# A change to a kernel

A Trainium2 kernel in raw Bass. Each change is traced through the code before it is run; then its result is given, and at the end why.

## The inputs

From the reference program:

~~~python
kernel_name = 'mk_lm_tower_d2_tok_ids256_r4_a52c7a'
~~~

The reference program's inputs, by name, type and shape:

~~~text
x: int32 [16, 256]
L0_tok_emb: float32 [64, 128]
L0_tok_pos: float32 [8, 128]
L0_tok_lw1: float32 [128, 256]
L0_tok_lb1: float32 [256]
L0_tok_lw2: float32 [256, 128]
L0_tok_lb2: float32 [128]
L0_tok_lln_g: float32 [128]
L0_tok_lln_b: float32 [128]
L0_tok_pool_w: float32 [128, 128]
L0_tok_pool_b: float32 [128]
L0_tok_msg_w1: float32 [256, 128]
L0_tok_msg_b1: float32 [128]
L0_tok_msg_w2: float32 [128, 128]
L0_tok_msg_b2: float32 [128]
L0_tok_upd_w1: float32 [256, 128]
L0_tok_upd_b1: float32 [128]
L0_tok_upd_w2: float32 [128, 128]
L0_tok_upd_b2: float32 [128]
L0_tok_mln_g: float32 [128]
L0_tok_mln_b: float32 [128]
L0_tok_bc_w: float32 [128, 128]
L0_tok_bc_b: float32 [128]
L0_tok_fln_g: float32 [128]
L0_tok_fln_b: float32 [128]
L0_tok_head_w: float32 [128, 64]
L0_attn_in_W: float32 [128, 64]
L0_attn_in_b: float32 [128]
L0_attn_A_W: float32 [2, 128, 128]
L0_attn_B_W: float32 [2, 128, 128]
L0_attn_B_b: float32 [2, 128]
L0_attn_C_W: float32 [2, 128, 128]
L0_attn_C_b: float32 [2, 128]
L0_attn_D_W: float32 [2, 128, 128]
L0_attn_D_b: float32 [2, 128]
L0_attn_ln_w: float32 [2, 128]
L0_attn_ln_b: float32 [2, 128]
L0_attn_out_W: float32 [64, 128]
L0_attn_out_b: float32 [64]
L0_ffn_gate_w: float32 [64, 8]
L0_ffn_gate_b: float32 [8]
L0_ffn_w1: float32 [8, 64, 256]
L0_ffn_b1: float32 [8, 256]
L0_ffn_w2: float32 [8, 256, 64]
L0_ffn_b2: float32 [8, 64]
L1_attn_Wq: float32 [64, 64]
L1_attn_Wk: float32 [64, 64]
L1_attn_Wv: float32 [64, 64]
L1_attn_Wo: float32 [64, 64]
L1_ffn_gamma: float32 [64]
L1_ffn_beta: float32 [64]
L1_ffn_Wr: float32 [64, 8]
L1_ffn_br: float32 [8]
L1_ffn_W1: float32 [8, 64, 128]
L1_ffn_b1: float32 [8, 128]
L1_ffn_W2: float32 [8, 128, 64]
L1_ffn_b2: float32 [8, 64]
~~~

## The kernel

This version passes the check below. Parts that the changes do not touch are left out, as marked.

~~~python
from contextlib import ExitStack
import numpy as np
# ... lines 3 to 8 stand in the diff
ACT = mybir.ActivationFunctionType
AX = mybir.AxisListType
P = 128
ROWS, STEPS = 16, 256
VOCAB, CHUNK, DIM = 64, 8, 128
HID, MODEL = 128, 64
NCHUNK = STEPS // CHUNK
NCV = NCHUNK * ROWS
WINDOW, ROUNDS = 4, 3
PAIRS = CHUNK // 2
TILES = ROWS * STEPS // P
HALVES = STEPS // P
# ... lines 21 to 26 stand in the diff
FRONT = {}
RNN = {}
VEC = {}
HALF = {}
ROW = {}
def _columns(table, parts):
    at = 0
    for name, width in parts:
        table[name] = (at, at + width)
        at += width
    return at
N_FRONT = _columns(FRONT, [("ident", P), ("lw1", 2 * DIM), ("lw2", 2 * DIM), ("pool", DIM), ("msg_self", DIM),
                           ("msg_nbr", DIM), ("msg_w2T", DIM), ("upd_self", DIM), ("upd_agg", DIM),
                           ("upd_w2", DIM), ("bc_w", DIM), ("head", MODEL)])
N_RNN = _columns(RNN, [("A0", HID), ("A1", HID), ("B0", HID), ("B1", HID), ("C0", HID), ("C1", HID),
# ... lines 42 to 53 stand in the diff
        def sb(name, shape, dt=F32):
# ... lines 55 to 60 stand in the diff
        vecs = sb("vecs", [P, N_VEC])
        half_w = sb("half_w", [MODEL, N_HALF])
# ... lines 63 to 69 stand in the diff
        def F(name):
            return front_w[:, FRONT[name][0]:FRONT[name][1]]
        def R(name):
            return rnn_w[:, RNN[name][0]:RNN[name][1]]
        def V(name, n=P):
            return vecs[0:n, VEC[name][0]:VEC[name][1]]
        def H64(name):
            return half_w[:, HALF[name][0]:HALF[name][1]]
        def B(name, n=P):
# ... lines 79 to 96 stand in the diff
        chunk_bc = sb("chunk_bc", [P, NCV])
        w_agg = sb("w_agg", [P, DIM])
# ... lines 99 to 105 left out
        combsq = sb("combsq", [P, NCHUNK, P])
        stats = sb("stats", [P, PAIRS, 6])
        mv = sb("mv", [P, PAIRS, 2])
        small = [sb(f"small{n}", [P, TILES]) for n in range(4)]
        small_i = sb("small_i", [P, TILES], I32)
        hres = sb("hres", [P, TILES, MODEL])
# ... lines 112 to 118 stand in the diff
        hs = sb("hs", [P, 2, 2, P])
        x2T = sb("x2T", [P, 4, P])
# ... lines 121 to 125 left out
        glog = sb("glog", [P, TILES, EXPERTS])
        ga = sb("ga", [P, TILES, EXPERTS])
        gb = sb("gb", [P, TILES, EXPERTS])
        hot = sb("hot", [P, TILES, EXPERTS])
        hot2 = sb("hot2", [P, TILES, EXPERTS])
# ... lines 131 to 145 stand in the diff
            if name not in events:
                events[name] = ctx.enter_context(nc.semaphore(name))
            return events[name]
        block = ctx.enter_context(nc.Block())
        @block.sync
        def _(sp):
            sp.dma_start(tok_i[0:VOCAB, :], tok[0:1, :].to_broadcast([VOCAB, PAIRS * NCV])).then_inc(ev("front_in"), 16)
# ... lines 153 to 165 stand in the diff
                               hres[:, n, :]).then_inc(ev("stored"), 16)
            pool.wait_ge(ev("stored"), 16 * TILES)
            for h in range(HALVES):
# ... lines 169 to 174 stand in the diff
                return nc.tensor.matmul(o, l, r, start=start, stop=stop)
            pe.wait_ge(ev("weights_in"), 16)
# ... lines 177 to 179 left out
            mm(bank[1][:, 0:DIM], F("msg_w2T"), F("upd_agg"))
            mm(bank[1][:, 128:129], F("upd_agg"), V("msg_b2"))
            mm(bank[1][:, 192:256], flnb_rep[:, :], F("head"))
            mm(bank[1][0:MODEL, 256:320], H64("Wq"), H64("Wk"))
            mm(bank[1][0:MODEL, 320:384], H64("Wv"), H64("WoT")).then_inc(ev("products"), 1)
# ... lines 185 to 189 left out
            for m in range(2):
                mm(bank[2 + m][:, :], F("lw1")[:, m * P:(m + 1) * P], feat[:, :]).then_inc(ev("fc1"), 1)
            pe.wait_ge(ev("gelu2"), 2)
# ... lines 193 to 196 left out
            t.then_inc(ev("fc2"), 1)
            pe.wait_ge(ev("onehot"), 1)
# ... lines 199 to 203 left out
            mm(bank[6][:, :], F("pool"), feat[:, :]).then_inc(ev("pooled"), 1)
            for r in range(ROUNDS):
                pe.wait_ge(ev("chunk_h"), r + 1)
                mm(bank[0][:, :], F("msg_self"), chunk_h[:, :])
                mm(bank[1][:, :], F("msg_nbr"), chunk_h[:, :]).then_inc(ev("msg_mm"), 1)
                mm(bank[2][:, :], F("upd_self"), chunk_h[:, :], True, False)
                pe.wait_ge(ev("agg"), r + 1)
                mm(bank[2][:, :], w_agg[:, :], agg[:, :], False, True).then_inc(ev("upd_mm"), 1)
# ... lines 212 to 224 left out
            mm(bank[1][:, :], bcb_c[:, :], ones[0:1, :], False, True).then_inc(ev("bc_mm"), 1)
            for c in range(CHUNK):
# ... lines 227 to 229 left out
                mm(bank[2 + c % 4][:, :], tablen[q, k, :], onehot[q, k, :]).then_inc(ev("comb_mm"), 1)
            pe.wait_ge(ev("combsq"), CHUNK)
# ... lines 232 to 237 left out
            def turn():
                for g in range(TILES // 4):
                    n = turned[0]
                    if n >= 4:
                        pe.wait_ge(ev("turn_copied"), n - 3)
                    for j in range(4):
                        t = nc.tensor.transpose(bank[n % 4][0:MODEL, j * P:(j + 1) * P],
                                                unorm[:, 4 * g + j, :], ident)
                    t.then_inc(ev("turned"), 1)
                    turned[0] += 1
            pe.wait_ge(ev("unorm"), 1)
            turn()
            for g in range(TILES // 4):
                pe.wait_ge(ev("turn_copied"), g + 1)
                if g >= 4:
                    pe.wait_ge(ev("x1T"), g - 3)
                mm(bank[4 + g % 4][:, :], H64("in_W"), uT[0:MODEL, g * 512:(g + 1) * 512]).then_inc(ev("x1_mm"), 1)
            pe.wait_ge(ev("x1T"), TILES // 4)
# ... lines 256 to 270 left out
            def block_out(l, k, x):
# ... lines 272 to 277 left out
                mm(bank[4 + l][:, 0:HID], x, skip_w[:, l, :], False, True).then_inc(ev(f"pre{l}_mm"), 1)
            inputs_into(0, 0, x1T[:, 0:P])
            for p in range(TILES + 4):
                first, second = p < TILES, 2 <= p < TILES + 2
                for c in range(CHUNK):
# ... lines 283 to 294 left out
                    if c == 2 and 4 <= p <= TILES + 3:
                        pe.wait_ge(ev("x3T"), p - 3)
                        mm(bank[7][:, P:P + MODEL], x3T[:, (p - 4) % 2, :], R("out")).then_inc(ev("out_mm"), 1)
                if 1 <= p <= TILES:
                    pe.wait_ge(ev("xhat0"), p)
                    nc.tensor.transpose(bank[6][:, 0:P], xhat[:, 0, :], ident).then_inc(ev("xhat0_T"), 1)
                if 3 <= p <= TILES + 2:
# ... lines 302 to 304 left out
                    nc.tensor.transpose(bank[7][:, 0:P], xhat[:, 1, :], ident).then_inc(ev("xhat1_T"), 1)
                if 1 <= p <= TILES:
                    pe.wait_ge(ev("x2T"), p)
# ... lines 308 to 341 stand in the diff
                m.then_inc(ev("gate_mm"), 1)
# ... lines 343 to 356 stand in the diff
                pe.wait_ge(ev("turn_copied"), 16 + g + 1)
                if g >= 2:
                    pe.wait_ge(ev("gT"), g - 1)
                mm(bank[4 + g % 2][0:MODEL, :], qk_w[:, :], uT[0:MODEL, g * 512:(g + 1) * 512]
                   ).then_inc(ev("g_mm"), 1)
            pe.wait_ge(ev("gT"), TILES // 4)
            def tokens(h, b):
                return slice((h * ROWS + b) * P, (h * ROWS + b + 1) * P)
# ... lines 365 to 372 left out
            def context(b):
# ... lines 374 to 377 left out
                mm(y[:, 0:MODEL], attnT[:, b % 2, 0, :], vmix[:, b % 2, 0, :])
                mm(y[:, MODEL:2 * MODEL], attnT[:, b % 2, 1, :], vmix[:, b % 2, 0, :], True, False)
                mm(y[:, MODEL:2 * MODEL], attnT[:, b % 2, 2, :], vmix[:, b % 2, 1, :], False, True
                   ).then_inc(ev("ctx_mm"), 1)
            scores(0)
            for b in range(ROWS):
                if b + 1 < ROWS:
# ... lines 385 to 395 stand in the diff
            act.dma_start(emb_sb[0:VOCAB, :], emb).then_inc(ev("emb_in"), 16)
            act.dma_start(emb_sb[VOCAB:P, :], emb).then_inc(ev("emb_in"), 16)
            for q in range(2):
                act.dma_start(pos_sb[VOCAB * q:VOCAB * (q + 1), :, :].rearrange("p k d -> p (k d)"),
                              pos[q:q + 1, :].to_broadcast([VOCAB, PAIRS * DIM])).then_inc(ev("emb_in"), 16)
            act.dma_start(half_w[:, :], half).then_inc(ev("half_in"), 16)
# ... lines 402 to 408 stand in the diff
            act.wait_ge(ev("front_in"), 64)
            for m in range(2):
                act.wait_ge(ev("fc1"), m + 1)
                fn(gelu2[:, m, :], bank[2 + m][:, :], ACT.Gelu, bias=V(f"lb1_{m}")).then_inc(ev("gelu2"), 1)
            for r in range(ROUNDS):
                for d in range(WINDOW + 1):
                    w = slice(d * ROWS, NCV)
# ... lines 416 to 420 left out
                    fn(o, act_in[:, d % 2, w], ACT.Gelu, bias=V("msg_b1")).then_inc(ev("msg_act"), 1)
                act.wait_ge(ev("upd_mm"), r + 1)
                fn(upd_in[:, :], bank[2][:, :], ACT.Gelu, bias=b_agg[:, :]).then_inc(ev("upd_act"), 1)
            for c in range(CHUNK):
                act.wait_ge(ev("comb"), c + 1)
                fn(combsq[:, :, c * ROWS:(c + 1) * ROWS], comb[:, :, c, :], ACT.Square).then_inc(ev("combsq"), 1)
            copied = [0]
            def copy_turned(**kw):
                for g in range(TILES // 4):
                    n = copied[0]
                    act.wait_ge(ev("turned"), n + 1)
                    fn(uT[0:MODEL, g * 512:(g + 1) * 512], bank[n % 4][0:MODEL, :], ACT.Identity, **kw
                       ).then_inc(ev("turn_copied"), 1)
                    copied[0] += 1
            copy_turned()
            for g in range(TILES // 4):
                act.wait_ge(ev("x1_mm"), g + 1)
                fn(x1T[:, g * 512:(g + 1) * 512], bank[4 + g % 4][:, :], ACT.Identity, bias=V("in_b")
                   ).then_inc(ev("x1T"), 1)
            for p in range(TILES + 2):
                for c in range(CHUNK):
                    for l, k in ((0, p), (1, p - 2)):
                        if not 0 <= k < TILES:
                            continue
                        col = slice(c * ROWS, (c + 1) * ROWS)
                        act.wait_ge(ev(f"preact{l}"), k * CHUNK + c + 1)
                        if k >= 2 and c == 0:
# ... lines 448 to 473 stand in the diff
            def rsqrt(y, x, t, yi):
                ts(yi, x.bitcast(I32), 1, None, ALU.logical_shift_right)
                dve.drain()
                ts(y.bitcast(I32), yi, -1.0, RSQRT_SEED, ALU.mult, ALU.add)
                for _ in range(3):
                    dve.drain()
                    tt(t, y, y, ALU.mult)
# ... lines 481 to 483 left out
                    last = stt(y, t, 1.5, y, ALU.add, ALU.mult)
                dve.drain()
                return last
            def per_tile(x, n=TILES, d=MODEL):
                return x.unsqueeze(2).to_broadcast([P, n, d])
            def per_feature(x, n, d):
                return x.unsqueeze(1).to_broadcast([P, n, d])
            def norm4(src, dst):
# ... lines 492 to 497 left out
                ts(small[1][:, 0:PAIRS], mv[:, :, 1], EPS, None, ALU.add)
                dve.drain()
                rsqrt(small[0][:, 0:PAIRS], small[1][:, 0:PAIRS], small[2][:, 0:PAIRS], small_i[:, 0:PAIRS])
                for k in range(PAIRS):
                    last = ts(dst[:, k, :], src[:, k, :], mv[:, k, 0:1], small[0][:, k:k + 1],
                              ALU.subtract, ALU.mult)
# ... lines 504 to 510 stand in the diff
            dve.drain()
            dve.wait_ge(ev("emb_in"), 64)
            tt(table[:, :, :], pos_sb[:, :, :], per_feature(emb_sb[:, :], PAIRS, DIM), ALU.add)
# ... lines 514 to 516 left out
            ts(flnb_rep[:, :], ones[:, 0:P], V("fln_b"), None, ALU.mult).then_inc(ev("flnb_rep"), 1)
            ts(onehot[:, :, :].rearrange("p k n -> p (k n)"), tok_i[:, :], V("vocab"), None, ALU.is_equal
               ).then_inc(ev("onehot"), 1)
            dve.wait_ge(ev("table_T"), 1)
            ts(feat[:, :], bank[0][:, :], V("lln_g"), V("lln_b"), ALU.mult, ALU.add).then_inc(ev("feat"), 1)
# ... lines 522 to 537 left out
            for l in range(2):
                tt(cd_b[:, l, :], B(f"C_b{l}"), B(f"D_b{l}"), ALU.add)
                last = tt(skip_w[:, l, :], R(f"D{l}"), ident, ALU.add)
            last.then_inc(ev("skip_w"), 1)
# ... lines 542 to 544 left out
            dve.wait_ge(ev("fc2"), 1)
# ... lines 546 to 555 left out
            ts(feat[:, :], bank[5][:, :], 1.0 / CHUNK, None, ALU.mult).then_inc(ev("chunk_mean"), 1)
            dve.wait_ge(ev("pooled"), 1)
            ts(chunk_h[:, :], bank[6][:, :], V("pool_b"), None, ALU.add).then_inc(ev("chunk_h"), 1)
            for r in range(ROUNDS):
# ... lines 560 to 580 left out
                tt(agg[:, :], agg[:, :], inv_cnt[:, :], ALU.mult).then_inc(ev("agg"), 1)
# ... lines 582 to 586 left out
                norm4(raw, act_in[:, 1, :].rearrange("p (k d) -> p k d", k=PAIRS)).then_inc(ev("h_norm"), 1)
# ... lines 588 to 608 left out
            def norm(h, twice=False):
# ... lines 610 to 624 left out
                if twice:
                    tt(small[3][:, :], small[3][:, :], small[0][:, :], ALU.mult)
                    dve.drain()
                    tt(small[3][:, :], small[3][:, :], small[0][:, :], ALU.mult)
                    dve.drain()
                    ts(small[1][:, :], small[3][:, :], EPS, None, ALU.add)
                    dve.drain()
                    nc.vector.tensor_copy(small[3][:, :], small[0][:, :])
                    dve.drain()
# ... lines 634 to 640 stand in the diff
                ls = slice(layers[0][0], layers[-1][0] + 1) if layers else None
                for l, k in layers:
                    dve.wait_ge(ev(f"pre{l}_mm"), k + 1)
                    tt(pre[:, l, :], bank[4 + l][:, 0:HID], cd_b[:, l, :], ALU.add).then_inc(ev(f"pre{l}_used"), 1)
                if layers:
# ... lines 646 to 655 left out
                    for l, k in layers:
                        ts(xhat[:, l, :], pre[:, l, :], rmv[:, l, 0:1], small[0][:, l:l + 1],
                           ALU.subtract, ALU.mult).then_inc(ev(f"xhat{l}"), 1)
                if 4 <= p:
# ... lines 660 to 662 left out
                    tt(hres[:, p - 4, :], hres[:, p - 4, :], usq[:, p - 4, :], ALU.add).then_inc(ev("h_out"), 1)
                for l, k in layers:
                    dve.wait_ge(ev(f"xhat{l}_T"), k + 1)
                    o = x2T[:, k % 4, :] if l == 0 else x3T[:, k % 2, :]
                    ts(o, bank[6 + l][:, 0:P], V(f"ln_w{l}"), V(f"ln_b{l}"), ALU.mult, ALU.add
                       ).then_inc(ev(f"x{l + 2}T"), 1)
                dve.drain()
            def first_of(src, dst):
                tt(dst, src, per_feature(B("down"), TILES, EXPERTS), ALU.mult)
                dve.drain()
                nc.vector.tensor_reduce(small[3][:, :], dst, AX.X, ALU.max)
                dve.drain()
                tt(dst, dst, per_tile(small[3][:, :], TILES, EXPERTS), ALU.is_equal)
            def gate_logits(bias, n):
                dve.wait_ge(ev("gate_mm"), n)
                tt(glog[:, :, :], bank[7][:, 0:TILES * EXPERTS].rearrange("p (t e) -> p t e", e=EXPERTS),
                   per_feature(bias, TILES, EXPERTS), ALU.add)
                dve.drain()
# ... lines 681 to 715 stand in the diff
            dve.drain()
            ts(hot2[:, :, :], ga[:, :, :], 0.0, None, ALU.is_equal)
            dve.drain()
            first_of(hot2[:, :, :], hot[:, :, :])
            dve.drain()
            tt(cum[0][:, :, :], hot[:, 0:ROWS, :], hot[:, ROWS:TILES, :], ALU.add)
# ... lines 722 to 731 left out
            tt(before[:, 0, :, :], cum[1 - a][:, :, :], hot[:, 0:ROWS, :], ALU.subtract)
            dve.drain().then_inc(ev("hot"), 1)
            dve.wait_ge(ev("gate_exp"), 1)
            nc.vector.tensor_reduce(small[1][:, :], gb[:, :, :], AX.X, ALU.add)
            dve.drain()
# ... lines 737 to 749 stand in the diff
                sc = bank[b % 2]
                if b >= 2:
                    dve.wait_ge(ev("ctx_mm"), b - 1)
                stt(attnT[:, b % 2, 0, :], sc[:, 0:P], 0.0, tri, ALU.max, ALU.mult)
                ts(attnT[:, b % 2, 1, :], sc[:, P:2 * P], 0.0, None, ALU.max)
                stt(attnT[:, b % 2, 2, :], sc[:, 2 * P:3 * P], 0.0, tri, ALU.max, ALU.mult)
                nc.vector.tensor_copy(vmix[:, b % 2, :, :].rearrange("p h d -> p (h d)"), bank[2 + b % 2][:, 0:2 * MODEL]
# ... lines 757 to 759 left out
                for h in range(HALVES):
                    last = stt(hrow[:, h * ROWS + b, :], bank[6 + b % 2][:, h * MODEL:(h + 1) * MODEL],
                               V(f"inv_count{h}"), hrow[:, h * ROWS + b, :], ALU.mult, ALU.add)
# ... lines 763 to 768 stand in the diff
            dve.drain()
            first_of(hot2[:, :, :], hot[:, :, :])
            dve.drain()
            stt(gb[:, :, :], hot[:, :, :], -FINITE / 2, ga[:, :, :], ALU.mult, ALU.add)
            dve.drain()
            nc.vector.tensor_reduce(small[0][:, :], gb[:, :, :], AX.X, ALU.max).then_inc(ev("gate_shift"), 1)
# ... lines 775 to 783 left out
            tt(small[2][:, :], small[1][:, :], small[3][:, :], ALU.mult)
            tt(ga[:, :, :], hot[:, :, :], per_tile(small[3][:, :], TILES, EXPERTS), ALU.mult)
            dve.drain()
            tt(gb[:, :, :], hot2[:, :, :], per_tile(small[2][:, :], TILES, EXPERTS), ALU.mult)
# ... lines 788 to 795 stand in the diff
    r = lambda n: a["L0_attn_" + n]
    e1 = lambda n: a["L0_ffn_" + n]
    at = lambda n: a["L1_attn_" + n]
    e2 = lambda n: a["L1_ffn_" + n]
    f32 = np.float32
    p = np.arange(P)
    tok = a["x"].reshape(ROWS, NCHUNK, PAIRS, 2).transpose(3, 2, 1, 0).reshape(2, PAIRS * NCV)
    pos = t("pos").reshape(PAIRS, 2, DIM).transpose(1, 0, 2).reshape(2, PAIRS * DIM)
    halves = lambda w: w.reshape(2, P, DIM).transpose(1, 0, 2).reshape(P, 2 * DIM)
    front = np.concatenate([np.eye(P, dtype=f32), t("lw1"), halves(t("lw2")), t("pool_w"), t("msg_w1")[:DIM],
                            t("msg_w1")[DIM:], t("msg_w2").T, t("upd_w1")[:DIM], t("upd_w1")[DIM:], t("upd_w2"),
                            t("bc_w"), t("head_w")], 1)
    tri = (p[:, None] <= p[None, :]).astype(f32)
    rnn = np.concatenate([r(n)[l].T for n in ("A_W", "B_W", "C_W", "D_W") for l in range(2)]
                         + [r("out_W").T, tri], 1)
# ... lines 811 to 825 stand in the diff
    return {k + "_dram": np.ascontiguousarray(v) for k, v in arrays.items()}
def kernel(**inputs):
# ... lines 828 to 831 left out
    args = {k[:-5]: nc.dram_tensor(k, v.shape, mybir.dt.from_np(v.dtype), kind="ExternalInput").ap()
            for k, v in arrays.items()}
    out = nc.dram_tensor("out_dram", (ROWS, STEPS, MODEL), F32, kind="ExternalOutput").ap()
    tower(nc, out=out, **args)
    got = run_bass_kernel_spmd(nc, [arrays], core_ids=[0])
    return got.results[0]["out_dram"]
~~~

## The check

Each version is built for the chip and then run in the instruction-level simulator with its race detector on. The run must end, and the outputs must be finite and agree with the reference within bounds. A version can fail by a data race, a semaphore race, a deadlock, NaN or inf, wrong values, a read of memory that it has not written, or a refusal by the build. The simulator fills memory that was never written with NaN and refuses most reads of bytes that still belong to an earlier tile.

## Change 1, to the kernel above

~~~diff
--- before.py
+++ after.py
@@ -3,6 +3,7 @@
 import concourse.bass as bass
 from concourse import mybir
 F32 = mybir.dt.float32
+BF16 = mybir.dt.bfloat16
 I32 = mybir.dt.int32
 U32 = mybir.dt.uint32
 ALU = mybir.AluOpType
@@ -21,6 +22,8 @@
 EXPERTS = 8
 F1, F2 = 256, 128
 CAPACITY = -(-5 * ROWS * STEPS // (4 * EXPERTS))
+SLOTS = EXPERTS * CAPACITY
+XT = CAPACITY // P
 EPS = 1e-5
 RSQRT_SEED = float(0x5F3759DF)
 FINITE = 3.4028234663852886e38
@@ -42,12 +45,13 @@
                        ("D0", HID), ("D1", HID), ("out", MODEL), ("tri", P)])
 N_VEC = _columns(VEC, [(n, 1) for n in ("vocab", "lln_g", "lln_b", "lb1_0", "lb1_1", "pool_b", "msg_b1", "msg_b2",
                                         "upd_b1", "mln_g", "mln_b", "fln_g", "fln_b", "in_b", "ln_w0", "ln_w1",
-                                        "ln_b0", "ln_b1", "inv_count0", "inv_count1")])
+                                        "ln_b0", "ln_b1", "inv_count0", "inv_count1", "gamma2", "beta2")
+                 + tuple(f"b1_top2_{e}" for e in range(EXPERTS))])
 N_HALF = _columns(HALF, [("in_W", HID), ("gate", EXPERTS), ("Wq", MODEL), ("Wk", MODEL), ("Wv", MODEL),
-                         ("WoT", MODEL), ("Wr", EXPERTS), ("gamma", 1), ("beta", 1)])
+                         ("WoT", MODEL), ("Wr", EXPERTS)])
 N_ROW = _columns(ROW, [("lb2", DIM), ("C_b0", HID), ("C_b1", HID), ("D_b0", HID), ("D_b1", HID), ("B_b0", HID),
                        ("B_b1", HID), ("bc_b", DIM), ("upd_b2", DIM), ("out_b", MODEL), ("gate_b", EXPERTS), ("br", EXPERTS),
-                       ("down", EXPERTS), ("b2_top1", EXPERTS * MODEL), ("b2_top2", EXPERTS * MODEL)])
+                       ("down", EXPERTS), ("base", EXPERTS), ("b2_top1", EXPERTS * MODEL), ("b2_top2", EXPERTS * MODEL)])
 def tower(nc, tok, emb, pos, front, rnn, vec, half, row, w1a, w2a, w1b, w2b, out, dbg=None, stage=9):
     ctx = ExitStack()
     with ctx:
@@ -55,6 +59,8 @@
             return ctx.enter_context(nc.sbuf_tensor(name, shape, dt))
         def sem(name):
             return ctx.enter_context(nc.semaphore(name))
+        slots_x = nc.dram_tensor("slots_x", (SLOTS, MODEL), F32, kind="Internal").ap()
+        slots_y = nc.dram_tensor("slots_y", (SLOTS, MODEL), F32, kind="Internal").ap()
         scratch = nc.dram_tensor("h_time_major", (STEPS, ROWS * MODEL), F32, kind="Internal").ap()
         front_w = sb("front_w", [P, N_FRONT])
         rnn_w = sb("rnn_w", [P, N_RNN])
@@ -63,7 +69,10 @@
         rows = sb("rows", [P, N_ROW])
         w1_top1 = sb("w1_top1", [MODEL + 1, EXPERTS, 2, P])
         w2_top1 = sb("w2_top1", [P, EXPERTS, 2, MODEL])
-        w1_top2 = sb("w1_top2", [MODEL + 1, EXPERTS, F2])
+        w1_top2 = sb("w1_top2", [P, EXPERTS * F2])
+        w1_hi = sb("w1_hi", [P, EXPERTS * F2], BF16)
+        w1_mid = sb("w1_mid", [P, EXPERTS * F2], BF16)
+        w1_lo = sb("w1_lo", [P, EXPERTS * F2], BF16)
         w2_top2 = sb("w2_top2", [P, EXPERTS, MODEL])
         ones = sb("ones", [P, NCV])
         mean_col = sb("mean_col", [P, 1])
@@ -79,18 +88,28 @@
             return rows[0:n, ROW[name][0]:ROW[name][1]]
         ident = F("ident")
         tri = R("tri")
-        tok_i = sb("tok_i", [P, PAIRS * NCV], I32)
-        onehot = sb("onehot", [P, PAIRS, NCV])
+        shared = sb("shared", [P, 7680])
+        def carve(at, dims, dt=F32):
+            n = int(np.prod(dims))
+            view = shared[:, at:at + n]
+            view = view if dt is F32 else view.bitcast(dt)
+            if len(dims) == 2:
+                view = view.rearrange("p (a b) -> p a b", a=dims[0])
+            if len(dims) == 3:
+                view = view.rearrange("p (a b c) -> p a b c", a=dims[0], b=dims[1])
+            return view, at + n
+        tok_i, at = carve(0, [PAIRS * NCV], I32)
+        onehot, at = carve(at, [PAIRS, NCV])
+        gelu2, at = carve(at, [2, NCV])
+        act_in, at = carve(at, [2, NCV])
+        act_out, at = carve(at, [2, NCV])
         emb_sb = sb("emb_sb", [P, DIM])
         pos_sb = sb("pos_sb", [P, PAIRS, DIM])
         table = sb("table", [P, PAIRS, DIM])
         tablen = sb("tablen", [P, PAIRS, DIM])
         feat = sb("feat", [P, NCV])
-        gelu2 = sb("gelu2", [P, 2, NCV])
         chunk_h = sb("chunk_h", [P, NCV])
         selfp = sb("selfp", [P, NCV])
-        act_in = sb("act_in", [P, 2, NCV])
-        act_out = sb("act_out", [P, 2, NCV])
         agg = sb("agg", [P, NCV])
         inv_cnt = sb("inv_cnt", [P, NCV])
         upd_in = sb("upd_in", [P, NCV])
@@ -112,7 +131,7 @@
         hrow = sb("hrow", [P, TILES, MODEL])
         unorm = sb("unorm", [P, TILES, MODEL])
         usq = sb("usq", [P, TILES, MODEL])
-        uT = sb("uT", [MODEL + 1, TILES * P])
+        uT = sb("uT", [MODEL, TILES * P])
         x1T = comb[:, :, :, :].rearrange("p n c b -> p (n c b)")
         cd_b = sb("cd_b", [P, 2, HID])
         skip_w = sb("skip_w", [P, 2, HID])
@@ -131,15 +150,32 @@
         coef = sb("coef", [P, TILES, EXPERTS])
         before = sb("before", [P, HALVES, ROWS, EXPERTS])
         cum = [sb(f"cum{n}", [P, ROWS, EXPERTS]) for n in range(2)]
-        hidden = sb("hidden", [P, 2, 2, 2 * P])
-        ycomb = sb("ycomb", [P, EXPERTS, MODEL])
+        place = sb("place", [P, TILES])
+        slot_in = sb("slot_in", [P, TILES], I32)
+        slot_of = sb("slot_of", [P, TILES], I32)
+        xs, at = carve(0, [EXPERTS * XT, MODEL])
+        xsT = sb("xsT", [MODEL + 1, 2, CAPACITY])
+        hid1, at = carve(at, [2, 2, CAPACITY])
+        ys, at = carve(at, [2, XT * MODEL])
+        ys = ys.rearrange("p q (t d) -> p q t d", d=MODEL)
+        guard, at = carve(at, [2, 8 * MODEL])
+        guard = [guard[:, 0, :], guard[:, 1, :]]
+        gmask, at = carve(at, [8 * MODEL], I32)
+        x1213 = x1T.bitcast(BF16)
+        x12 = x1213[:, 0:TILES * P]
+        x13 = x1213[:, TILES * P:2 * TILES * P]
+        x32, at = carve(0, [2, 512])
+        hidden, at = carve(at, [3, 512])
+        ycomb, at = carve(at, [4, EXPERTS, MODEL])
+        vmix, at = carve(at, [2, HALVES * MODEL])
+        vmix = vmix.rearrange("p q (h d) -> p q h d", h=HALVES)
+        attnT, at = carve(at, [2 * 3, P])
+        attnT = attnT.rearrange("p (q n) t -> p q n t", q=2)
         yred = sb("yred", [P, 4, MODEL])
-        ymask = sb("ymask", [P, MODEL], I32)
         qk_w = sb("qk_w", [MODEL, MODEL])
         vo_w = sb("vo_w", [MODEL, MODEL])
+        unorm2 = combsq
         gT = combsq[0:MODEL, :, :].rearrange("p n t -> p (n t)")
-        vmix = sb("vmix", [P, 2, HALVES, MODEL])
-        attnT = sb("attnT", [P, 2, 3, P])
         bank = [ctx.enter_context(nc.psum_tensor(f"bank{n}", [P, 512], F32)) for n in range(8)]
         events = {}
         def ev(name):
@@ -153,13 +189,38 @@
             sp.dma_start(tok_i[VOCAB:P, :], tok[1:2, :].to_broadcast([VOCAB, PAIRS * NCV])).then_inc(ev("front_in"), 16)
             sp.dma_start(vecs[:, :], vec).then_inc(ev("front_in"), 16)
             sp.dma_start(rows[:, :], row.to_broadcast([P, N_ROW])).then_inc(ev("front_in"), 16)
-            sp.wait_ge(ev("hrow_used"), 2)
+            sp.wait_ge(ev("scattered"), 16 * TILES)
+            for e in range(EXPERTS):
+                sp.dma_start(xs[:, e * XT:(e + 1) * XT, :], slots_x[e * CAPACITY:(e + 1) * CAPACITY, :]
+                             .rearrange("(t p) d -> p t d", p=P)).then_inc(ev(f"xs{e}"), 16)
+            for e in range(EXPERTS):
+                sp.wait_ge(ev("ys"), e + 1)
+                sp.dma_start(slots_y[e * CAPACITY:(e + 1) * CAPACITY, :].rearrange("(t p) d -> p t d", p=P),
+                             ys[:, e % 2, :, :]).then_inc(ev("ys_stored"), 16)
+            sp.wait_ge(ev("hrow_used"), 1)
             for h in range(HALVES):
                 sp.dma_start(out.rearrange("b (h p) d -> h p b d", h=HALVES)[h],
                              hrow[:, h * ROWS:(h + 1) * ROWS, :]).then_inc(ev("written"), 16)
             sp.wait_ge(ev("written"), 16 * HALVES)
         @block.gpsimd
         def _(pool):
+            pool.memset(unorm[:, :, :], 0.0)
+            pool.drain()
+            zero = unorm[:, :, :].rearrange("p t d -> p (t d)")[:, 0:SLOTS * MODEL // (2 * P)]
+            for h in range(2):
+                pool.dma_start(slots_x.rearrange("(h p n) d -> h p (n d)", h=2, p=P)[h], zero
+                               ).then_inc(ev("slots_zeroed"), 16)
+            pool.wait_ge(ev("experts_in"), 80)
+            pool.tensor_copy(w1_hi[:, :], w1_top2[:, :])
+            pool.drain()
+            pool.tensor_tensor(w1_top2[:, :], w1_top2[:, :], w1_hi[:, :], ALU.subtract)
+            pool.drain()
+            pool.tensor_copy(w1_mid[:, :], w1_top2[:, :])
+            pool.drain()
+            pool.tensor_copy(w1_lo[MODEL:P, :], w1_hi[MODEL:P, :])
+            pool.drain()
+            pool.tensor_tensor(w1_lo[0:MODEL, :], w1_top2[0:MODEL, :], w1_mid[0:MODEL, :], ALU.subtract)
+            pool.drain().then_inc(ev("w1_parts"), 1)
             for n in range(TILES):
                 pool.wait_ge(ev("h_out"), n + 1)
                 pool.dma_start(scratch[n * CHUNK:(n + 1) * CHUNK, :].rearrange("c (b d) -> (c b) d", b=ROWS),
@@ -169,6 +230,18 @@
                 pool.dma_start(hrow[:, h * ROWS:(h + 1) * ROWS, :],
                                scratch[h * P:(h + 1) * P, :].rearrange("p (b d) -> p b d", b=ROWS)
                                ).then_inc(ev("by_rows"), 16)
+            pool.wait_ge(ev("slots_zeroed"), 32)
+            pool.wait_ge(ev("slot"), 1)
+            for n in range(TILES):
+                pool.indirect_dma_start(slots_x, bass.IndirectOffsetOnAxis(ap=slot_in[:, n:n + 1], axis=0),
+                                        unorm[:, n, :], None, bounds_check=SLOTS - 1, oob_is_err=False
+                                        ).then_inc(ev("scattered"), 16)
+            pool.wait_ge(ev("ys_stored"), 16 * EXPERTS)
+            for n in range(TILES):
+                pool.indirect_dma_start(usq[:, n, :], None, slots_y,
+                                        bass.IndirectOffsetOnAxis(ap=slot_of[:, n:n + 1], axis=0),
+                                        bounds_check=SLOTS - 1, oob_is_err=False
+                                        ).then_inc(ev(f"gathered{n // 8}"), 16)
         @block.tensor
         def _(pe):
             def mm(o, l, r, start=True, stop=True):
@@ -308,34 +381,6 @@
                     if p >= 3:
                         pe.wait_ge(ev("state1"), (p - 2) * CHUNK)
                     inputs_into(1, p - 1, x2T[:, (p - 1) % 4, :])
-            def experts(tag, hidden_blocks, per_unit, w1, w2):
-                units = EXPERTS // per_unit
-                def first(it, u):
-                    pe.wait_ge(ev(f"hidden_{tag}"), it * 2 * units + (u + 1))
-                    for j in range(2):
-                        m = mm(bank[u % 2][:, j * 256:(j + 1) * 256], w1(u % units, j),
-                               uT[:, bass.ds(it * 512 + 256 * (u // units), 256)])
-                    m.then_inc(ev(f"fc1_{tag}"), 1)
-                def second(it, u):
-                    pe.wait_ge(ev(f"hidden_{tag}"), it * 2 * units + (u + 3))
-                    for t in range(2):
-                        tile = 2 * (u // units) + t
-                        if u % units == 0:
-                            pe.wait_ge(ev(f"y_used_{tag}"), it * 4 + (tile + 1))
-                        for j in range(2):
-                            e = u % units * per_unit + (j if per_unit == 2 else 0)
-                            m = mm(bank[4 + tile][:, e * MODEL:(e + 1) * MODEL],
-                                   hidden[:, u % 2, j, t * P:(t + 1) * P], w2(e, j),
-                                   per_unit == 2 or j == 0, per_unit == 2 or j == 1)
-                        if u % units == units - 1:
-                            m.then_inc(ev(f"y_{tag}"), 1)
-                    pe.drain().then_inc(ev(f"hid_used_{tag}"), 1)
-                with pe.Fori(0, TILES // 4) as it:
-                    first(it, 0)
-                    for u in range(2 * units):
-                        if u + 1 < 2 * units:
-                            first(it, u + 1)
-                        second(it, u)
             def gates(w, n):
                 for t in range(TILES):
                     m = mm(bank[7][:, t * EXPERTS:(t + 1) * EXPERTS], uT[0:MODEL, t * P:(t + 1) * P], w)
@@ -343,14 +388,44 @@
             pe.wait_ge(ev("unorm"), 2)
             turn()
             pe.wait_ge(ev("turn_copied"), 16)
-            pe.wait_ge(ev("experts_in"), 64)
+            pe.wait_ge(ev("experts_in"), 80)
             gates(H64("gate"), 0)
             pe.wait_ge(ev("hot"), 1)
             mm(bank[6][:, 0:TILES * EXPERTS], tri, hot[:, :, :].rearrange("p t e -> p (t e)"), True, False)
             mm(bank[6][:, 0:TILES * EXPERTS], ones[:, 0:P], before[:, :, :, :].rearrange("p h b e -> p (h b e)"),
                False, True).then_inc(ev("place_mm"), 1)
-            pe.wait_ge(ev("coef"), 1)
-            experts("a", 2, 1, lambda u, j: w1_top1[:, u, j, :], lambda e, j: w2_top1[:, e, j, :])
+            def places_T(e):
+                pe.wait_ge(ev(f"xs{e}"), 16)
+                if e:
+                    pe.wait_ge(ev("xsT"), 2 * e)
+                for t in range(XT):
+                    m = nc.tensor.transpose(bank[t // 4][0:MODEL, (t % 4) * P:(t % 4 + 1) * P],
+                                            xs[:, e * XT + t, :], ident)
+                m.then_inc(ev("xs_T"), 1)
+            def places_fc1(e):
+                pe.wait_ge(ev("xsT"), 2 * e + 2)
+                if e:
+                    pe.wait_ge(ev("hid1"), 3 * e)
+                for m in range(2):
+                    mm(bank[2 + m][:, :], w1_top1[:, e, m, :], xsT[:, e % 2, 0:512]).then_inc(ev("fc1_a"), 1)
+                for m in range(2):
+                    t = mm(bank[4][:, m * P:(m + 1) * P], w1_top1[:, e, m, :], xsT[:, e % 2, 512:CAPACITY])
+                t.then_inc(ev("fc1_a"), 1)
+            def places_fc2(e):
+                pe.wait_ge(ev("hid1"), 3 * e + 3)
+                if e >= 2:
+                    pe.wait_ge(ev("ys"), e - 1)
+                for t in range(XT):
+                    for j in range(2):
+                        m = mm(bank[5 + e % 2][:, t * MODEL:(t + 1) * MODEL],
+                               hid1[:, e % 2, j, t * P:(t + 1) * P], w2_top1[:, e, j, :], j == 0, j == 1)
+                m.then_inc(ev("fc2_a"), 1)
+            places_T(0)
+            for e in range(EXPERTS):
+                places_fc1(e)
+                if e + 1 < EXPERTS:
+                    places_T(e + 1)
+                places_fc2(e)
             pe.wait_ge(ev("unorm"), 3)
             turn()
             for g in range(TILES // 4):
@@ -385,11 +460,44 @@
                     scores(b + 1)
                 context(b)
             pe.wait_ge(ev("unorm"), 4)
-            turn()
-            pe.wait_ge(ev("turn_copied"), 32)
+            for g in range(TILES // 4):
+                if g >= 2:
+                    pe.wait_ge(ev("x32"), g - 1)
+                for j in range(4):
+                    t = nc.tensor.transpose(bank[g % 2][:, j * P:(j + 1) * P],
+                                            unorm2[:, 4 * g + j, :], ident)
+                t.then_inc(ev("turned2"), 1)
+            pe.wait_ge(ev("x32"), TILES // 4)
             gates(H64("Wr"), 1)
-            pe.wait_ge(ev("coef"), 2)
-            experts("b", 1, 2, lambda u, j: w1_top2[:, 2 * u + j, :], lambda e, j: w2_top2[:, e, :])
+            pe.wait_ge(ev("w1_parts"), 1)
+            def unit(c, e):
+                return c * EXPERTS + e
+            def fc1(c, e):
+                n = unit(c, e)
+                pe.wait_ge(ev("x13"), c + 1)
+                if n >= 3:
+                    pe.wait_ge(ev("hidden"), n - 2)
+                z, w, x = bank[n % 3][:, :], slice(e * F2, (e + 1) * F2), slice(c * 512, (c + 1) * 512)
+                mm(z, w1_hi[:, w], x12[:, x], True, False)
+                mm(z, w1_mid[:, w], x12[:, x], False, False)
+                mm(z, w1_lo[:, w], x13[:, x], False, True).then_inc(ev("fc1_b"), 1)
+            def fc2(c, e):
+                n = unit(c, e)
+                pe.wait_ge(ev("hidden"), n + 1)
+                for t in range(4):
+                    if e == 0 and c:
+                        pe.wait_ge(ev("y_used"), 4 * (c - 1) + t + 1)
+                    m = mm(bank[4 + t][:, e * MODEL:(e + 1) * MODEL], hidden[:, n % 3, t * P:(t + 1) * P],
+                           w2_top2[:, e, :])
+                m.then_inc(ev("fc2_b"), 1)
+            units = [(c, e) for c in range(TILES // 4) for e in range(EXPERTS)]
+            pe.wait_ge(ev("coef"), 1)
+            fc1(*units[0])
+            fc1(*units[1])
+            for n, u in enumerate(units):
+                if n + 2 < len(units):
+                    fc1(*units[n + 2])
+                fc2(*u)
         @block.scalar
         def _(act):
             act.dma_start(front_w[:, :], front).then_inc(ev("weights_in"), 16)
@@ -402,7 +510,8 @@
             act.dma_start(rnn_w[:, :], rnn).then_inc(ev("rnn_in"), 16)
             act.dma_start(w1_top1[:, :, :, :].rearrange("p e j f -> p (e j f)"), w1a).then_inc(ev("experts_in"), 16)
             act.dma_start(w2_top1[:, :, :, :].rearrange("p e j f -> p (e j f)"), w2a).then_inc(ev("experts_in"), 16)
-            act.dma_start(w1_top2[:, :, :].rearrange("p e f -> p (e f)"), w1b).then_inc(ev("experts_in"), 16)
+            for h in range(2):
+                act.dma_start(w1_top2[h * MODEL:(h + 1) * MODEL, :], w1b).then_inc(ev("experts_in"), 16)
             act.dma_start(w2_top2[:, :, :].rearrange("p e f -> p (e f)"), w2b).then_inc(ev("experts_in"), 16)
             def fn(o, i, f, **kw):
                 return nc.scalar.activation(o, i, f, **kw)
@@ -448,26 +557,45 @@
                             act.wait_ge(ev(f"pre{l}_mm"), k - 1)
                         fn(hs[:, l, k % 2, col], bank[2 * l + k % 2][:, col], ACT.Tanh
                            ).then_inc(ev(f"state{l}"), 1)
-            def experts(tag, f, units):
-                act.sem_inc(ev(f"hidden_{tag}"), 2)
-                with act.Fori(0, TILES // 4) as it:
-                    for u in range(2 * units):
-                        act.wait_ge(ev(f"fc1_{tag}"), it * 2 * units + (u + 1))
-                        act.wait_ge(ev(f"hid_used_{tag}"), it * 2 * units + (u + 1))
-                        fn(hidden[:, u % 2, :, :].rearrange("p j t -> p (j t)"), bank[u % 2][:, :], f
-                           ).then_inc(ev(f"hidden_{tag}"), 1)
             copy_turned()
             act.wait_ge(ev("gate_shift"), 1)
             fn(gb[:, :, :], ga[:, :, :], ACT.Exp).then_inc(ev("gate_exp"), 1)
-            experts("a", ACT.Relu, EXPERTS)
+            for e in range(EXPERTS):
+                act.wait_ge(ev("xs_T"), e + 1)
+                if e >= 2:
+                    act.wait_ge(ev("fc1_a"), 3 * (e - 1))
+                fn(xsT[0:MODEL, e % 2, 0:512], bank[0][0:MODEL, :], ACT.Copy).then_inc(ev("xsT"), 1)
+                fn(xsT[0:MODEL, e % 2, 512:CAPACITY], bank[1][0:MODEL, 0:P], ACT.Copy).then_inc(ev("xsT"), 1)
+                if e >= 2:
+                    act.wait_ge(ev("fc2_a"), e - 1)
+                for m in range(2):
+                    act.wait_ge(ev("fc1_a"), 3 * e + m + 1)
+                    fn(hid1[:, e % 2, m, 0:512], bank[2 + m][:, :], ACT.Relu).then_inc(ev("hid1"), 1)
+                act.wait_ge(ev("fc1_a"), 3 * e + 3)
+                fn(hid1[:, e % 2, :, 512:CAPACITY], bank[4][:, 0:2 * P].rearrange("p (m t) -> p m t", m=2), ACT.Relu
+                   ).then_inc(ev("hid1"), 1)
             copy_turned()
             for g in range(TILES // 4):
                 act.wait_ge(ev("g_mm"), g + 1)
                 fn(gT[:, g * 512:(g + 1) * 512], bank[4 + g % 2][0:MODEL, :], ACT.Copy).then_inc(ev("gT"), 1)
-            copy_turned(scale=H64("gamma"), bias=H64("beta"))
+            for g in range(TILES // 4):
+                x = slice(g * 512, (g + 1) * 512)
+                act.wait_ge(ev("turned2"), g + 1)
+                if g >= 2:
+                    act.wait_ge(ev("x13"), g - 1)
+                fn(x32[:, g % 2, :], bank[g % 2][:, :], ACT.Identity, scale=V("gamma2"), bias=V("beta2"))
+                act.drain()
+                fn(uT[0:MODEL, x], x32[0:MODEL, g % 2, :], ACT.Copy)
+                fn(x12[:, x], x32[:, g % 2, :], ACT.Copy)
+                act.drain().then_inc(ev("x32"), 1)
             act.wait_ge(ev("gate_shift"), 2)
             fn(small[1][:, :], small[0][:, :], ACT.Exp).then_inc(ev("gate_exp"), 1)
-            experts("b", ACT.Gelu, EXPERTS // 2)
+            for n in range(EXPERTS * TILES // 4):
+                act.wait_ge(ev("fc1_b"), n + 1)
+                if n >= 3:
+                    act.wait_ge(ev("fc2_b"), n - 2)
+                fn(hidden[:, n % 3, :], bank[n % 3][:, :], ACT.Gelu, bias=V(f"b1_top2_{n % EXPERTS}")
+                   ).then_inc(ev("hidden"), 1)
         @block.vector
         def _(dve):
             tt, ts, stt = nc.vector.tensor_tensor, nc.vector.tensor_scalar, nc.vector.scalar_tensor_tensor
@@ -504,7 +632,7 @@
                 return last
             nc.vector.memset(ones[:, :], 1.0)
             nc.vector.memset(mean_col[:, :], 1.0 / DIM)
-            nc.vector.memset(uT[MODEL:MODEL + 1, :], 1.0)
+            nc.vector.memset(xsT[MODEL:MODEL + 1, :, :], 1.0)
             nc.vector.memset(inv_cnt[:, WINDOW * ROWS:], 1.0 / (WINDOW + 1))
             for n in range(WINDOW):
                 nc.vector.memset(inv_cnt[:, n * ROWS:(n + 1) * ROWS], 1.0 / (n + 1))
@@ -634,7 +762,11 @@
                     rsqrt(small[0][:, :], small[1][:, :], small[2][:, :], small_i[:, :])
                     tt(small[0][:, :], small[0][:, :], small[3][:, :], ALU.mult)
                     dve.drain()
-                tt(unorm[:, :, :], unorm[:, :, :], per_tile(small[0][:, :]), ALU.mult).then_inc(ev("unorm"), 1)
+                for q in range(2 if twice else 1):
+                    o = unorm2[:, :, q * MODEL:(q + 1) * MODEL] if twice else unorm[:, :, :]
+                    last = tt(o, unorm[:, :, :], per_tile(small[0][:, :]), ALU.mult)
+                last.then_inc(ev("unorm"), 1)
+            dve.wait_ge(ev("slots_zeroed"), 32)
             norm(hres)
             for p in range(1, TILES + 4):
                 layers = [(l, k) for l, k in ((0, p - 1), (1, p - 3)) if 0 <= k < TILES]
@@ -681,35 +813,6 @@
                 nc.vector.tensor_reduce(small[0][:, :], glog[:, :, :], AX.X, ALU.max)
                 dve.drain()
                 return tt(ga[:, :, :], glog[:, :, :], per_tile(small[0][:, :], TILES, EXPERTS), ALU.subtract)
-            def experts(tag, b2, guard):
-                dve.sem_inc(ev(f"y_used_{tag}"), 4)
-                dve.sem_inc(ev(f"hid_used_{tag}"), 2)
-                y2 = ycomb[:, :, :].rearrange("p e d -> p (e d)")
-                with dve.Fori(0, TILES // 4) as it:
-                    for tl in range(4):
-                        dve.wait_ge(ev(f"y_{tag}"), it * 4 + (tl + 1))
-                        tt(y2, bank[4 + tl][:, :], b2, ALU.add).then_inc(ev(f"y_used_{tag}"), 1)
-                        dve.drain()
-                        c = coef[:, bass.ds(it * 4 + tl, 1), :].rearrange("p t e -> p (t e)")
-                        tt(ycomb[:, :, :], ycomb[:, :, :], c.unsqueeze(2).to_broadcast([P, EXPERTS, MODEL]), ALU.mult)
-                        dve.drain()
-                        y, lo, hi, absy = (yred[:, n, :] for n in range(4))
-                        nc.vector.tensor_reduce(y, ycomb[:, :, :].rearrange("p e d -> p d e"), AX.X, ALU.add)
-                        dve.drain()
-                        if guard:
-                            ts(lo, y, -FINITE, -1e4, ALU.is_lt, ALU.mult)
-                            ts(hi, y, FINITE, 1e4, ALU.is_gt, ALU.mult)
-                            ts(absy, y, -FINITE, None, ALU.is_ge)
-                            dve.drain()
-                            tt(lo, lo, hi, ALU.add)
-                            stt(ymask[:, :], y, FINITE, absy, ALU.is_le, ALU.mult)
-                            dve.drain()
-                            nc.vector.copy_predicated(lo, ymask[:, :], y)
-                            dve.drain()
-                            y = lo
-                        h = hrow[:, bass.ds(it * 4 + tl, 1), :].rearrange("p t d -> p (t d)")
-                        tt(h, h, y, ALU.add)
-                        dve.drain()
             dve.wait_ge(ev("by_rows"), 32)
             norm(hrow)
             gate_logits(B("gate_b"), 1).then_inc(ev("gate_shift"), 1)
@@ -737,13 +840,48 @@
             nc.vector.reciprocal(small[2][:, :], small[1][:, :])
             dve.drain()
             dve.wait_ge(ev("place_mm"), 1)
-            stt(ga[:, :, :], bank[6][:, 0:TILES * EXPERTS].rearrange("p (t e) -> p t e", e=EXPERTS), float(CAPACITY),
-                hot[:, :, :], ALU.is_le, ALU.mult)
-            dve.drain()
-            tt(coef[:, :, :], ga[:, :, :], per_tile(small[2][:, :], TILES, EXPERTS), ALU.mult
-               ).then_inc(ev("coef"), 1)
-            dve.drain()
-            experts("a", B("b2_top1"), True)
+            counts = bank[6][:, 0:TILES * EXPERTS].rearrange("p (t e) -> p t e", e=EXPERTS)
+            tt(ga[:, :, :], counts, hot[:, :, :], ALU.mult)
+            tt(gb[:, :, :], hot[:, :, :], per_feature(B("base"), TILES, EXPERTS), ALU.mult)
+            dve.drain()
+            nc.vector.tensor_reduce(place[:, :], ga[:, :, :], AX.X, ALU.add)
+            nc.vector.tensor_reduce(small[0][:, :], gb[:, :, :], AX.X, ALU.add)
+            dve.drain()
+            stt(slot_of[:, :], place[:, :], float(CAPACITY), small[0][:, :], ALU.min, ALU.add)
+            ts(small[1][:, :], place[:, :], float(CAPACITY), float(SLOTS), ALU.is_gt, ALU.mult)
+            tt(small[3][:, :], place[:, :], small[0][:, :], ALU.add)
+            ts(place[:, :], place[:, :], float(CAPACITY), None, ALU.is_le)
+            dve.drain()
+            tt(slot_in[:, :], small[1][:, :], small[3][:, :], ALU.add)
+            tt(place[:, :], place[:, :], small[2][:, :], ALU.mult)
+            dve.drain().then_inc(ev("slot"), 1)
+            for e in range(EXPERTS):
+                dve.wait_ge(ev("fc2_a"), e + 1)
+                if e >= 2:
+                    dve.wait_ge(ev("ys_stored"), 16 * (e - 1))
+                b2 = rows[:, ROW["b2_top1"][0] + e * MODEL:ROW["b2_top1"][0] + (e + 1) * MODEL]
+                tt(ys[:, e % 2, :, :], bank[5 + e % 2][:, 0:XT * MODEL].rearrange("p (t d) -> p t d", d=MODEL),
+                   per_feature(b2, XT, MODEL), ALU.add).then_inc(ev("ys"), 1)
+            for g in range(4):
+                dve.wait_ge(ev(f"gathered{g}"), 16 * 8)
+                q = slice(8 * g, 8 * g + 8)
+                y = usq[:, q, :].rearrange("p t d -> p (t d)")
+                lo, hi = guard[0], guard[1]
+                tt(usq[:, q, :], usq[:, q, :], per_tile(place[:, q], 8), ALU.mult)
+                dve.drain()
+                ts(lo, y, -FINITE, -1e4, ALU.is_lt, ALU.mult)
+                ts(hi, y, FINITE, 1e4, ALU.is_gt, ALU.mult)
+                dve.drain()
+                tt(lo, lo, hi, ALU.add)
+                dve.drain()
+                ts(hi, y, -FINITE, None, ALU.is_ge)
+                dve.drain()
+                stt(gmask[:, :], y, FINITE, hi, ALU.is_le, ALU.mult)
+                dve.drain()
+                nc.vector.copy_predicated(lo, gmask[:, :], y)
+                dve.drain()
+                tt(hrow[:, q, :], hrow[:, q, :], guard[0].rearrange("p (t d) -> p t d", d=MODEL), ALU.add)
+            dve.drain()
             norm(hrow)
             for b in range(ROWS):
                 dve.wait_ge(ev("score_mm"), b + 1)
@@ -763,6 +901,17 @@
                 last.then_inc(ev("ctx"), 1)
             dve.drain()
             norm(hrow, twice=True)
+            for g in range(TILES // 4):
+                x = slice(g * 512, (g + 1) * 512)
+                low = slice(MODEL, P)
+                dve.wait_ge(ev("x32"), g + 1)
+                nc.vector.tensor_copy(x13[0:MODEL, x], x12[0:MODEL, x])
+                tt(x32[low, g % 2, :], x32[low, g % 2, :], x12[low, x], ALU.subtract)
+                dve.drain()
+                nc.vector.tensor_copy(x12[low, x], x32[low, g % 2, :])
+                dve.drain()
+                tt(x13[low, x], x32[low, g % 2, :], x12[low, x], ALU.subtract)
+                dve.drain().then_inc(ev("x13"), 1)
             gate_logits(B("br"), 2)
             dve.drain()
             ts(hot2[:, :, :], ga[:, :, :], 0.0, None, ALU.is_equal)
@@ -788,8 +937,21 @@
             dve.drain()
             tt(coef[:, :, :], ga[:, :, :], gb[:, :, :], ALU.add).then_inc(ev("coef"), 1)
             dve.drain()
-            experts("b", B("b2_top2"), False)
-            dve.drain().then_inc(ev("hrow_used"), 2)
+            for c in range(TILES // 4):
+                dve.wait_ge(ev("fc2_b"), EXPERTS * (c + 1))
+                for t in range(4):
+                    tt(ycomb[:, t, :, :].rearrange("p e d -> p (e d)"), bank[4 + t][:, :], B("b2_top2"), ALU.add
+                       ).then_inc(ev("y_used"), 1)
+                dve.drain()
+                for t in range(4):
+                    tt(ycomb[:, t, :, :], ycomb[:, t, :, :],
+                       coef[:, 4 * c + t, :].unsqueeze(2).to_broadcast([P, EXPERTS, MODEL]), ALU.mult)
+                dve.drain()
+                for t in range(4):
+                    nc.vector.tensor_reduce(yred[:, t, :], ycomb[:, t, :, :].rearrange("p e d -> p d e"), AX.X, ALU.add)
+                dve.drain()
+                tt(hrow[:, 4 * c:4 * c + 4, :], hrow[:, 4 * c:4 * c + 4, :], yred[:, :, :], ALU.add)
+            dve.drain().then_inc(ev("hrow_used"), 1)
 def _program_inputs(x):
     a = {k: np.ascontiguousarray(v) for k, v in x.items()}
     t = lambda n: a["L0_tok_" + n]
@@ -811,15 +973,16 @@
     inv = (1.0 / np.maximum(np.arange(STEPS), 1)).astype(f32).reshape(HALVES, P)
     cols = [(p % VOCAB).astype(f32), t("lln_g"), t("lln_b"), t("lb1")[:P], t("lb1")[P:], t("pool_b"), t("msg_b1"),
             t("msg_b2"), t("upd_b1"), t("mln_g"), t("mln_b"), t("fln_g"), t("fln_b"), r("in_b"), r("ln_w")[0],
-            r("ln_w")[1], r("ln_b")[0], r("ln_b")[1], inv[0], inv[1]]
-    half = np.concatenate([r("in_W").T, e1("gate_w"), at("Wq"), at("Wk"), at("Wv"), at("Wo").T, e2("Wr"),
-                           e2("gamma")[:, None], e2("beta")[:, None]], 1)
+            r("ln_w")[1], r("ln_b")[0], r("ln_b")[1], inv[0], inv[1],
+            np.tile(e2("gamma"), 2), np.tile(e2("beta"), 2)] + [e2("b1")[e] for e in range(EXPERTS)]
+    half = np.concatenate([r("in_W").T, e1("gate_w"), at("Wq"), at("Wk"), at("Wv"), at("Wo").T, e2("Wr")], 1)
     row = np.concatenate([t("lb2"), r("C_b").reshape(-1), r("D_b").reshape(-1), r("B_b").reshape(-1), t("bc_b"),
                           t("upd_b2"), r("out_b"), e1("gate_b"), e2("br"), np.arange(EXPERTS, 0, -1).astype(f32),
+                          (np.arange(EXPERTS) * CAPACITY - 1).astype(f32),
                           e1("b2").reshape(-1), e2("b2").reshape(-1)])[None]
     w1a = np.concatenate([e1("w1"), e1("b1")[:, None, :]], 1).transpose(1, 0, 2).reshape(MODEL + 1, -1)
     w2a = e1("w2").reshape(EXPERTS, 2, P, MODEL).transpose(2, 0, 1, 3).reshape(P, -1)
-    w1b = np.concatenate([e2("W1"), e2("b1")[:, None, :]], 1).transpose(1, 0, 2).reshape(MODEL + 1, -1)
+    w1b = e2("W1").transpose(1, 0, 2).reshape(MODEL, -1)
     w2b = e2("W2").transpose(1, 0, 2).reshape(P, -1)
     arrays = {"tok": tok, "emb": t("emb"), "pos": pos, "front": front, "rnn": rnn, "vec": np.stack(cols, 1),
               "half": half, "row": row, "w1a": w1a, "w2a": w2a, "w1b": w1b, "w2b": w2b}
~~~

### Trace

1. The diff in order.
- Constants: SLOTS = 8·640 = 5120, XT = 5.
- Columns: gamma2, beta2 and eight b1 vectors in VEC; base in ROW; gamma and beta leave HALF.
- DRAM slots_x and slots_y. w1_top2 becomes 128 partitions, with bf16 w1_hi, w1_mid, w1_lo.
- `shared` [P, 7680] is carved three times from offset 0. uT drops to 64 partitions; place, slot_in, slot_of, xsT are new; unorm2 aliases combsq and x12/x13 alias x1T.
- sync: loads xs{e}, stores ys. gpsimd: zeroing, weight split, scatter, gather.
- tensor: places_T/fc1/fc2 on banks 0 to 6; later three-pass fc1 on banks 0 to 2 and fc2 on banks 4 to 7.
- scalar, vector: matching evacuations, slot arithmetic, guard, combine.
- Host: new columns, w1b without bias row.

2. Carves. First: 2048 + 2048 + 1024·3 = 7168. Second: xs 2560, hid1 to 5120, ys to 5760, guard to 6784, gmask to 7296. Third: x32 1024, hidden to 2560, ycomb to 4608, vmix to 4864, attnT to 5632. All are under 7680. SBUF: removed buffers total 39168 B per partition; shared 30720, bf16 weights 6144, xsT 5120 and small ones about 0.4 KiB replace them. Growth is near 3 KiB; the whole total cannot be formed.

3. Can xs land on tokens or onehot still in use? SP waits `ev("scattered"), 16 * TILES`; pool scatters after slot, which DVE raises after place_mm from PE. PE's reads of onehot and gelu2 precede that. For attnT over hid1 and ys: DVE passed gathered, which needs all eight stores and hence every fc2. Both overlaps close.

4. Zeroing. The pool memsets unorm, drains, and copies 1280 columns: 2·128·20 rows·64 covers 5120 rows exactly. DVE runs `dve.wait_ge(ev("slots_zeroed"), 32)` before norm(hres) rewrites unorm. Two increments of 16, waited as the full 32: sound.

5. Weight split. `experts_in` now has five DMAs and both waits are 80, the full total. hi, then w1_top2 minus hi, mid, then lo in partitions 0–63 and hi in 64–127, with drains between. Each Q7 core stays in its own partitions. PE computes hi·(x1+x2), mid·(x1+x2), lo·x1 + hi·x3: the intended product. PE waits w1_parts.

6. Slots. count is 1-based and base = 640e − 1. For e=0, count 1 gives slot 0; e=7, count 640 gives 5119. Overflow adds 5120: e=0, count 641 gives 640 + 5120 = 5760, above the bounds check of 5119, so it is dropped. slot_of clamps count to 640, and place becomes 0 for overflow. Rows read before writing? Unfilled slots are zero, and slots_y is stored for all eight experts. The update of place is drained before its own readers.

7. PE and ACT, first expert stage. e=0: places_T writes banks 0 and 1, ACT copies, xsT = 2; fc1 gives fc1_a 3, hid1 reaches 3, fc2 uses bank 5. e=1: places_T waits xsT ≥ 2; fc1 waits hid1 ≥ 3; fc2 uses bank 6, whose counts DVE read before raising slot. e=2: ACT waits fc1_a ≥ 3 for xsT buffer 0 and fc2_a ≥ 1 for hid1 buffer 0; PE's fc2 waits ys ≥ 1 for bank 5. e=7: hid1 ≥ 24. No cycle appears in PE or ACT. The 65th row of xsT is memset to 1.

8. Sync DMA semaphores. Loads have one semaphore per expert, `ev(f"xs{e}")`, waited at 16, so no mixture is possible. Gathers put eight DMAs on `gathered{n // 8}`, waited at 128, the full total. Those are sound.

9. Stores. SP runs `sp.wait_ge(ev("ys"), e + 1)`, then the DMA from `ys[:, e % 2, :, :]` with `.then_inc(ev("ys_stored"), 16)`. SP never waits for a store before issuing the next. DVE runs `if e >= 2: dve.wait_ge(ev("ys_stored"), 16 * (e - 1))` and then overwrites ys[e % 2].
At e=2: ys reached 2 after e=1, so stores 0 and 1 may both be in flight. The wait is ≥ 16, meant as store 0 finished. Can store 1 contribute? Both target ys_stored and no wait orders store 1's increments behind store 0's. The Trainium skill's DMA page says two in-flight DMAs sharing a semaphore let such a wait pass before the first has landed, and that completion on one issuing queue is not FIFO.

10. Does another wait in front of that write order it? DVE first waits fc2_a ≥ e + 1 = 3. PE's fc2(2) waits hid1 and ys ≥ 1; ys counts DVE's own additions, not stores. ACT's waits are on xs_T, fc1_a and fc2_a. The chain to fc2_a 3 contains no store completion. So at e=2 the value 16 can be met by increments from either store, or a mixture. At e=5 the wait is 64 with up to five stores issued, the fifth (e=4) among them: same ambiguity. At e=7 it is 96, with seven issued. Pool's final 128 is the total and is sound. The suspicion stands; if the count is met by store 1, DVE also overwrites ys[0] under store 0's read.

11. Second expert stage. turned2 banks 0 and 1 wait x32 ≥ g − 1; ACT waits x13 ≥ g − 1 before reusing x32[g % 2]. DVE's x32/x12 inputs both begin at partition 64. Units: n=3 waits hidden ≥ 1 for bank 0, n=63 waits 61; ACT waits fc2_b ≥ n − 2. y_used for c=1, t=0 is 1, for c=7, t=3 is 28. coef now has one increment and the wait is 1. unorm2 over gT: DVE has passed score_mm 16 before norm writes it. These close.

12. Weighing. Layout, slot arithmetic, banks and progress hold in the printed lines. The fault met first is the partial-count wait on ys_stored at e=2: two unordered DMA increments can meet one wait, on the program's structure rather than a rare value. A data race on ys follows from it, but the ambiguous wait comes before that write. The forecast is a semaphore race; the remaining doubt is whether the detector treats stores from one queue as completing in order.

Verdict before the run: it fails with a semaphore race (chance of passing: 27 in 100).

### Result

The version failed with a semaphore race.

~~~text
SemaphoreRace: DVE (I-7160) waits for semaphore $111 ys_stored >= 16, which can be met by SP (I-66) (incremented it to 16) and also by SP (I-68) (incremented it to 32): on hardware the wait may pass after either.
~~~

## Trying a fix

Step 9 found this fault. DVE's wait for `ys_stored` at 16 is the one at e=2; SP's I-66 and I-68, reaching 16 and 32, are stores 0 and 1. Separate counts for the two `ys` buffers are needed, and both totals before the gathers. The other printed DMA waits take full totals.

~~~diff
--- before.py
+++ after.py
@@ -197,5 +197,5 @@
                 sp.wait_ge(ev("ys"), e + 1)
                 sp.dma_start(slots_y[e * CAPACITY:(e + 1) * CAPACITY, :].rearrange("(t p) d -> p t d", p=P),
-                             ys[:, e % 2, :, :]).then_inc(ev("ys_stored"), 16)
+                             ys[:, e % 2, :, :]).then_inc(ev(f"ys_stored{e % 2}"), 16)
             sp.wait_ge(ev("hrow_used"), 1)
             for h in range(HALVES):
@@ -237,5 +237,6 @@
                                         unorm[:, n, :], None, bounds_check=SLOTS - 1, oob_is_err=False
                                         ).then_inc(ev("scattered"), 16)
-            pool.wait_ge(ev("ys_stored"), 16 * EXPERTS)
+            for q in range(2):
+                pool.wait_ge(ev(f"ys_stored{q}"), 16 * (EXPERTS // 2))
             for n in range(TILES):
                 pool.indirect_dma_start(usq[:, n, :], None, slots_y,
@@ -859,5 +860,5 @@
                 dve.wait_ge(ev("fc2_a"), e + 1)
                 if e >= 2:
-                    dve.wait_ge(ev("ys_stored"), 16 * (e - 1))
+                    dve.wait_ge(ev(f"ys_stored{e % 2}"), 16 * (e // 2))
                 b2 = rows[:, ROW["b2_top1"][0] + e * MODEL:ROW["b2_top1"][0] + (e + 1) * MODEL]
                 tt(ys[:, e % 2, :, :], bank[5 + e % 2][:, 0:XT * MODEL].rearrange("p (t d) -> p t d", d=MODEL),
~~~

At e=2 only store 0 can supply 16 on `ys_stored0`; store 2 follows that wait through `ys`. At e=7 stores 1, 3 and 5 supply 48. Each buffer totals 64, and the Pool queue waits for both. One more semaphore is used. The remaining risk lies in code behind the old stop: the gathers, the guard, the aliased buffers, or wrong values in the bf16 stage. The traced orders there hold, so a pass is more likely than not. Chance of passing: 75 in 100.

The patched version passed the check.

The run confirms that the patched version ends, without a reported race and with outputs within bounds; it was not run on a chip. The patch cures the fault. DVE may still refill buffer 0 while store 1 is in flight, so that overlap is kept; the price is one more semaphore. The three hunks were tested together, so none is proven alone. The printed lines show no other place to mend.

## Why change 1 failed

The Trainium skill's DMA page decides the case: two DMAs in flight on one semaphore let a partial wait pass early, and completion is not FIFO per issuing engine. Before the change there was no `ys` buffer and no `ys_stored`, so this wait did not exist.

By that page a chip could be harmed: sixteen engine increments could come from both stores while store 0 still reads `ys[:, 0]`, and DVE would then overwrite rows bound for `slots_y`.

The trace in hindsight. The forecast was right. Step 9 decided it, and step 10 closed the other route by following fc2_a 3 back to waits that include no store completion.

One false phrase is in step 9: "SP never waits for a store before issuing the next". This holds for store 1 after store 0. From e=2 on, SP's wait for ys ≥ 3 lies behind DVE's wait on ys_stored, so later stores are gated, though by the ambiguous count. The finding at e=2 is unaffected. Step 5's "Each Q7 core stays in its own partitions" is false too: the cores are counted from the operand's start partition, so the copy into `w1_lo[MODEL:P, :]` puts other cores on partitions 64 to 127 than those that wrote `w1_hi` there, and only the drains that step 5 names separate them. Step 10's last clause is too loose: within one ring a later store's increment comes after an earlier store's read, so sixteen increments all from store 1 would find store 0's reads done. The harm needs a count mixed from both stores, which leaves one engine's share of store 0 uncounted.

The recounted figures stand: 39168 B removed, 3200 B net growth in the buffers step 2 lists, waits of 16, 64 and 96 at e=2, 5 and 7.

Step 11's closing of unorm2 over gT rests on the left-out score lines; the patched version's run reported no race there. The failing run settles step 12's doubt: the checker does not take two stores from one queue as completing in order.

To carry over. When a wait takes only part of what DMAs add to a semaphore, check each increment that the wait does not count. It must be ordered after the wait or after the increments that the wait counts; if it is ordered after neither, the count does not show which DMA finished.
